# A change to a kernel

A Trainium2 kernel in raw Bass for eight cores. Each change is traced through the code before it is run; then its result is given, and at the end why.

## The inputs

From the reference program:

~~~python
kernel_name = 'mk_prb_d1_jaxref_2048_a8fe0f'
def setup_inputs(seed: int = 0):
    np.random.seed(seed)
    _w = jnp.asarray
    def _L0_attn_setup():
        import jax, jax.numpy as jnp
        import numpy as np
        D_MODEL = 2048
        N_HEADS = 16
        D_K = D_MODEL // N_HEADS
        EPS = 1e-06
        key = jax.random.key(seed)
        ks = jax.random.split(key, 9)
        s = 1.0 / np.sqrt(D_MODEL)
        return {'x': jax.random.normal(ks[0], (4, 4096, D_MODEL), dtype=jnp.float32), 'Wq': jax.random.normal(ks[1], (D_MODEL, D_MODEL), dtype=jnp.float32) * s, 'bq': jnp.zeros((D_MODEL,), dtype=jnp.float32), 'Wk': jax.random.normal(ks[2], (D_MODEL, D_MODEL), dtype=jnp.float32) * s, 'bk': jnp.zeros((D_MODEL,), dtype=jnp.float32), 'Wv': jax.random.normal(ks[3], (D_MODEL, D_MODEL), dtype=jnp.float32) * s, 'bv': jnp.zeros((D_MODEL,), dtype=jnp.float32), 'Wo': jax.random.normal(ks[4], (D_MODEL, D_MODEL), dtype=jnp.float32) * s, 'bo': jnp.zeros((D_MODEL,), dtype=jnp.float32)}
    _L0_attn_in = _L0_attn_setup()
    def _L0_ffn_setup():
        import jax, jax.numpy as jnp
        import numpy as np
        HIDDEN = 2048
        INTER = 5504
        LUT_SIZE = 16
        def _ghost_linear(x, idx, lut):
            w = lut[idx]
            return jnp.einsum('bsh,oh->bso', x, w)
        key = jax.random.key(seed)
        k_x, k_lut, k_g, k_u, k_d = jax.random.split(key, 5)
        x = jax.random.normal(k_x, (2, 4096, HIDDEN), dtype=jnp.float32)
        lut = jax.random.normal(k_lut, (LUT_SIZE,), dtype=jnp.float32) * 0.02
        gate_idx = jax.random.randint(k_g, (INTER, HIDDEN), 0, LUT_SIZE, dtype=jnp.int32)
        up_idx = jax.random.randint(k_u, (INTER, HIDDEN), 0, LUT_SIZE, dtype=jnp.int32)
        down_idx = jax.random.randint(k_d, (HIDDEN, INTER), 0, LUT_SIZE, dtype=jnp.int32)
        return {'x': x, 'lut': lut, 'gate_idx': gate_idx, 'up_idx': up_idx, 'down_idx': down_idx}
    _L0_ffn_in = _L0_ffn_setup()
    _d = {
        "L0_attn_x": _L0_attn_in["x"],
        "L0_attn_Wq": _L0_attn_in["Wq"],
        "L0_attn_bq": _L0_attn_in["bq"],
        "L0_attn_Wk": _L0_attn_in["Wk"],
        "L0_attn_bk": _L0_attn_in["bk"],
        "L0_attn_Wv": _L0_attn_in["Wv"],
        "L0_attn_bv": _L0_attn_in["bv"],
        "L0_attn_Wo": _L0_attn_in["Wo"],
        "L0_attn_bo": _L0_attn_in["bo"],
        "L0_ffn_lut": _L0_ffn_in["lut"],
        "L0_ffn_gate_idx": _L0_ffn_in["gate_idx"],
        "L0_ffn_up_idx": _L0_ffn_in["up_idx"],
        "L0_ffn_down_idx": _L0_ffn_in["down_idx"],
    }
    _x0 = _d["L0_attn_x"]
    _d["L0_attn_x"] = jax.random.normal(jax.random.fold_in(jax.random.key(seed), 1), (2, 4096, 2048), dtype=_x0.dtype)
    del _x0
    return _d
~~~

## The kernel

This version passes the check below. Parts that the changes do not touch are left out, as marked.

~~~python
import contextlib
import numpy as np
import ml_dtypes
import concourse.bass as bass
import concourse.mybir as mybir
from concourse.bass_utils import run_bass_kernel_spmd
F32 = mybir.dt.float32
BF16 = mybir.dt.bfloat16
I8 = mybir.dt.int8
I32 = mybir.dt.int32
U16 = mybir.dt.uint16
U8 = mybir.dt.uint8
AF = mybir.ActivationFunctionType
ALU = mybir.AluOpType
D = 2048
H = 16
S = 4096
T = 1024
NT = 32
OT = 8
FT = 6
DC = 16
IC = 43
NG = 2 * IC
NK = 3 * IC
NU = 4 * NT
NS = 3
WCH = 16
NW3 = 6
NVF = 6
LN_EPS = 1e-5
Z_EPS = 1e-6
def unit(u):
    if u < 4 * FT:
        return u % FT, u // FT
    return u // 4, u % 4
def first_unit(t):
    return t if t < FT else 4 * t
def vec_pairs(k):
    if k < 56:
        return 0 if k % 8 in (0, 3, 6) else 1
    if k < 64:
        return 1
    if k < 96:
        return 2 if k % 4 == 3 else 1
    return 1 if k % 4 == 3 else 2
def act_planes(k):
    return 8 - vec_pairs(k)
def ring_no(k, i):
    return 7 * k + (i - 1, i, i if i < VEC2 else i + 1)[vec_pairs(k)]
def min_needs(k, m):
    return PL0[k] + (m + 2, m + 1, m + 1 if m < VEC2 else m)[vec_pairs(k)]
# ... lines 53 to 56 left out
PL_ALL = PL0[NK]
# ... lines 58 to 60 left out
def planes_by_unit():
    out, n = [], 2
    for u in range(NU):
        if u >= 5:
            n += 2 if u < 7 else (4 if u % 5 == 0 else 3)
        out.append(n)
    return out
KW = 8
PL_A = planes_by_unit()
PL_Q = [PL_A[-1] + 13 * (g + 1) // 8 for g in range(2 * H)]
KS = 0
while PL0[KS + 2] <= PL_Q[-1]:
    KS += 2
PL_G = [PL_Q[-1] + 6 * (ic + 1) + (ic + 1) // 8 for ic in range(IC)]
PL_D = [PL_G[-1] + 43 + 46 * q for q in range(4)]
NCH = WCH + IC
NEV = NCH - 8 - (WCH - 1) + 1
def tile_at(planes):
    return max(k for k in range(NK + 1) if PL0[k] <= planes)
PRE_K = [tile_at(PL_G[-1]) + d for d in (2, 9, 16, 23)]
KA = tile_at(PL_A[NU - 7]) + 2
KF = tile_at(PL_Q[20])
KACT = tile_at(PL_G[IC - 4])
def gi_sync(k):
    return k < KW + 2 or KA <= k < KS + 2
def gi_act(k):
    return k >= KACT
def gi_count(k):
    return sum(1 for i in range(k % 2, k + 1, 2) if gi_sync(i) == gi_sync(k) and gi_act(i) == gi_act(k))
OIC = 4
def build():
    nc = bass.Bass("TRN2", target_bir_lowering=False, dynamic_dma_scratch_size=4096)
    xb = nc.dram_tensor("xb", [S, D], F32, kind="ExternalInput").ap()
    wk = nc.dram_tensor("wk", [4, 128, DC * 512], F32, kind="ExternalInput").ap()
    wv = nc.dram_tensor("wv", [4, 128, DC * 512], F32, kind="ExternalInput").ap()
    wq = nc.dram_tensor("wq", [4, 128, DC * 512], F32, kind="ExternalInput").ap()
    wo = nc.dram_tensor("wo", [4, 128, WCH * 512], F32, kind="ExternalInput").ap()
    bk = nc.dram_tensor("bk", [1, D], F32, kind="ExternalInput").ap()
    bv = nc.dram_tensor("bv", [128, D], F32, kind="ExternalInput").ap()
    xt = nc.dram_tensor("xt", [NT - FT, 128, D], F32, kind="ExternalInput").ap()
    bq = nc.dram_tensor("bq", [128, H], F32, kind="ExternalInput").ap()
    bo = nc.dram_tensor("bo", [128, D], F32, kind="ExternalInput").ap()
    gidx = nc.dram_tensor("gidx", [NK, 128, 2 * D], I8, kind="ExternalInput").ap()
    lut16 = nc.dram_tensor("lut16", [1, 16], F32, kind="ExternalInput").ap()
    dkc = nc.dram_tensor("dkc", [128, NT], F32, kind="ExternalInput").ap()
    epr = nc.dram_tensor("epr", [1, T], F32, kind="ExternalInput").ap()
    eye_in = nc.dram_tensor("eye_in", [128, 128], BF16, kind="ExternalInput").ap()
    y = nc.dram_tensor("y", [T, D], F32, kind="ExternalOutput").ap()
    wh = nc.dram_tensor("wh", [NK, 128, D], BF16, kind="Internal").ap()
    mrow = nc.dram_tensor("mrow", [NT - FT, 256], F32, kind="Internal").ap()
    rd = nc.dram_tensor("rd", [H, T], F32, kind="Internal").ap()
    es = contextlib.ExitStack()
    with es:
        def sb(stack, name, shape, dt):
            return stack.enter_context(nc.sbuf_tensor(name, shape, dt))
        def ps(name, shape, dt):
            return es.enter_context(nc.psum_tensor(name, shape, dt))
        def sem(name):
            return es.enter_context(nc.semaphore(name))
# ... lines 120 to 158 left out
        wk_bf = sb(esA, "wk_bf", [128, 4, DC, 512], BF16)
# ... lines 160 to 175 left out
        kfirst = sb(esS, "kfirst", [128, 8, 512], BF16)
# ... lines 177 to 188 left out
        QT = sb(esQ, "QT", [128, H, T], BF16)
# ... lines 190 to 219 left out
        xo = [sb(esD, f"xo{i}", [128, 512], F32) for i in range(4)] + xoB
        esD.close()
        wos = [wo_s0, wo_s1, wo_s2]
        kvb = [ps(f"kvb{i}", [128, 512], F32) for i in range(5)]
        pp = [ps(f"pp{i}", [128, 512], F32) for i in range(2)]
        with nc.psum_tensor("ps_t", [128, 8, 128], BF16) as ps_t:
# ... lines 226 to 234 left out
        dbank = [kvb[4], pp[0], pp[1], ps_o, kvb[0], kvb[1], kvb[2], kvb[3]]
# ... lines 236 to 272 left out
        s_k = sem("s_k")
        s_v = sem("s_v")
        s_kv = sem("s_kv")
        s_ke = sem("s_ke")
        s_ve = sem("s_ve")
# ... lines 278 to 306 left out
        s_ye = sem("s_ye")
        s_y = [sem(f"s_y{i}") for i in range(8)]
        def x_slot(t):
            return t % 4
        def x_round(t):
            return t // 4 + 1
        def xn_slot(t):
            return t % 3
        def xT(t, dc):
            if t < OT:
                return xown[:, dc, t * 128 : (t + 1) * 128]
            return xmid[t % 2][:, dc, :]
        def xT_half(t, g):
            return xown[:, g * 8 : (g + 1) * 8, t * 128 : (t + 1) * 128]
        def gi_sem(k):
            return (s_gia if gi_act(k) else s_gis if gi_sync(k) else s_gi)[k % 2]
        def dec_idx(eng, k):
            if k >= 2:
                eng.wait_ge(s_pl, PL0[k - 1])
                if vec_pairs(k - 2):
                    eng.wait_ge(s_mn, 7 * (k - 2) + (1, 1, VEC2 + 1)[vec_pairs(k - 2)])
            eng.dma_start(out=gi[k % 2][:], in_=gidx[k, :, :]).then_inc(gi_sem(k), 16)
        def dec_out(eng, k):
            eng.wait_ge(s_mn, 7 * (k + 1))
            eng.dma_start(out=wh[k, :, :], in_=wdec[k % 2][:].bitcast(BF16)).then_inc((s_whs if k < KS else s_wh)[k % 2], 16)
        def wh_done(eng, k):
            if k < KS:
                eng.wait_ge(s_whs[k % 2], 16 * (k // 2 + 1))
            else:
                eng.wait_ge(s_wh[k % 2], 16 * ((k - KS) // 2 + 1))
        rsc = []
        act_at = [0, 0]
        def dec_act(scalar, upto):
            while PL0[act_at[0]] + act_at[1] < min(upto, PL_ALL):
                k, i = act_at
                if i == 0:
                    scalar.wait_ge(s_e, k + 1)
                if i == 0 and vec_pairs(k) == 0:
                    if k >= 2:
                        wh_done(scalar, k - 2)
                    out = wdec[k % 2]
                else:
                    n = ring_no(k, i)
                    if n >= NS:
                        scalar.wait_ge(s_mn, n - NS + 1)
                    out = pln[n % NS]
                p = i if vec_pairs(k) else (i + 7) % 8
                scalar.activation(out[:], gi[k % 2][:].bitcast(BF16), AF.Abs, bias=bi8[:, p : p + 1],
                                  scale=rsc[p]).then_inc(s_pl, 1)
                if i == 0 and k + 1 < NK and gi_act(k + 1):
                    dec_idx(scalar, k + 1)
                act_at[1] += 1
                if act_at[1] == act_planes(k):
                    act_at[0], act_at[1] = k + 1, 0
        def dec_code(vector, k):
            w32 = gi[k % 2][:].bitcast(I32)
            vector.wait_ge(gi_sem(k), 16 * gi_count(k))
            vector.tensor_scalar(w32, w32, 0x0E010E01, 0x30003000, ALU.bitwise_and,
                                 ALU.bitwise_or).then_inc(s_e, 1)
        def pair_no(k):
            return 2 * PAIR0[k]
        def pair_xor(vector, k, i, w):
            vector.tensor_scalar(w[:].bitcast(I32), gi[k % 2][:].bitcast(I32), swi[:, i : i + 1], None,
                                 ALU.bitwise_xor).then_inc(s_pr, 1)
        def pair_pick(vector, i, w):
            vector.tensor_scalar(w[:], w[:], hi[:, i : i + 1], lo[:, i : i + 1], ALU.mult,
                                 ALU.max).then_inc(s_pr, 1)
        dve_at = [0]
        def dec_dve(vector, upto):
            while dve_at[0] < 7 * NK:
                k, m = divmod(dve_at[0], 7)
                need = min_needs(k, m)
                if need > upto:
                    return
                v, nxt = vec_pairs(k), vec_pairs(k + 1) if k + 1 < NK else 0
                w2 = pln[(7 * k + VEC2) % NS]
                if not (v == 2 and m == VEC2):
                    vector.wait_ge(s_pl, need)
                if m == 0:
                    if v:
                        vector.wait_ge(s_pr, pair_no(k) + 2)
                elif m in (1, 3) or (m == 2 and v < 2):
                    vector.drain()
                else:
                    vector.wait_ge(s_mn, 7 * k + m)
                vector.tensor_tensor(wdec[k % 2][:], wdec[k % 2][:], pln[(7 * k + m) % NS][:],
                                     ALU.min).then_inc(s_mn, 1)
                if v == 2 and m == 1:
                    vector.wait_ge(s_mn, 7 * k + 1)
                    pair_xor(vector, k, 6, w2)
                elif v == 2 and m == 2:
                    vector.wait_ge(s_pr, pair_no(k) + 3)
                    pair_pick(vector, 6, w2)
                elif m == 3 and k + 1 < NK:
                    dec_code(vector, k + 1)
                elif m == 4 and nxt:
                    vector.wait_ge(s_e, k + 2)
                    if k >= 1:
                        wh_done(vector, k - 1)
                    pair_xor(vector, k + 1, 7, wdec[(k + 1) % 2])
                elif m == 5 and nxt:
                    vector.wait_ge(s_pr, pair_no(k + 1) + 1)
                    pair_pick(vector, 7, wdec[(k + 1) % 2])
                dve_at[0] += 1
        def ln_root(scalar, t):
            scalar.wait_ge(s_var, t + 1)
            scalar.activation(sdev[:], mv[:, 1:2], AF.Sqrt, bias=lneps[:, 0:1]).then_inc(s_sq, 1)
        def ln_stats(vector, t):
            x_t = xts[x_slot(t)]
            vector.wait_ge(s_x[x_slot(t)], 16 * x_round(t))
            for c in range(4):
                vector.bn_stats(st6[:, c, :], x_t[:, c * 512 : (c + 1) * 512])
            vector.drain()
            vector.bn_aggr(mv[:], st6[:])
            vector.drain().then_inc(s_var, 1)
        def ln_scale(vector, t):
            vector.wait_ge(s_sq, t + 1)
            if t >= 2:
                vector.wait_ge(s_n1, t - 1)
            r = rstd[:, t % 2 : t % 2 + 1]
            vector.reciprocal(r, sdev[:])
            vector.drain()
            vector.scalar_tensor_tensor(nbias[:, t % 2 : t % 2 + 1], mv[:, 0:1], -1.0, r,
                                        ALU.mult, ALU.mult).then_inc(s_rs, 1)
        def ln_norm_lead(vector, t):
            x_t, xn = xts[x_slot(t)], xns[xn_slot(t)]
            if t >= 3:
                vector.wait_ge(s_t, 2 * (t - 2))
            vector.tensor_scalar(xn[:, 0:1024], x_t[:, 0:1024], mv[:, 0:1], rstd[:, t % 2 : t % 2 + 1],
                                 ALU.subtract, ALU.mult).then_inc(s_n0, 1)
        def ln_norm_act(scalar, t):
            x_t, xn = xts[x_slot(t)], xns[xn_slot(t)]
            scalar.wait_ge(s_rs, t + 1)
            if t >= 3:
                scalar.wait_ge(s_t, 2 * (t - 2))
            scalar.activation(xn[:, 1024:2048], x_t[:, 1024:2048], AF.Identity,
                              bias=nbias[:, t % 2 : t % 2 + 1],
                              scale=rstd[:, t % 2 : t % 2 + 1]).then_inc(s_n1, 1)
        def own_evict_a(scalar, t):
            scalar.wait_ge(s_t, 2 * t + 1)
            scalar.copy(xT_half(t, 0), ps_t[:]).then_inc(s_xa, 1)
        def own_evict_b(vector, t):
            vector.wait_ge(s_t, 2 * t + 2)
            vector.tensor_copy(xT_half(t, 1), ps_u).then_inc(s_xb, 1)
        def bias_mm(tensor, j):
            tensor.matmul(kfirst_bank[j][:], ones_r[:], bk_rowb[:, j * 512 : (j + 1) * 512],
                          start=True, stop=True).then_inc(s_bp, 1)
        def bias_evict(scalar, j):
            scalar.wait_ge(s_bp, j + 1)
            scalar.copy(bk_bf[:, j * 512 : (j + 1) * 512], kfirst_bank[j][:]).then_inc(s_be, 1)
        def own_pe(tensor, t):
            xn = xns[xn_slot(t)]
            for g in range(2):
                tensor.wait_ge(s_n1 if g else s_n0, t + 1)
                if t:
                    tensor.wait_ge(s_xb if g else s_xa, t)
                for c in range(8):
                    dc = g * 8 + c
                    i = tensor.transpose((ps_u if g else ps_t)[:, c, :],
                                         xn[:, dc * 128 : (dc + 1) * 128], eye_sb[:])
                i.then_inc(s_t, 1)
        def mid_load_half(sync, p, g):
            if p == FT and g == 0:
                sync.wait_ge(s_t, 2 * 4)
            else:
                sync.wait_ge(s_hs, 2 * (p - FT) + g)
            sync.dma_start(out=xh[:], in_=xb[p * 128 : (p + 1) * 128,
                                             g * 1024 : (g + 1) * 1024]).then_inc(s_xh, 16)
        def mid_load_xt(sync, p):
            if p == FT:
                sync.wait_ge(s_n0, 5)
                sync.wait_ge(s_n1, 5)
            else:
                sync.wait_ge(s_xc, p - FT)
            sync.dma_start(out=xtf[:], in_=xt[p - FT, :, :]).then_inc(s_xt, 16)
        def mid_row_out(sync, p):
            if p < OT:
                sync.wait_ge(s_ms, p - FT + 1)
            else:
                sync.wait_ge(s_var, p + 1)
            if p > FT:
                sync.wait_ge(s_md, 16 * (p - FT))
            if p < OT:
                sync.dma_start(out=mrw[:], in_=ms[:]).then_inc(s_mo, 16)
            else:
                sync.dma_start(out=mrw[:, 0:128], in_=mv[:, 0:1]).then_inc(s_mo, 16)
        def mid_row_put(sync, p):
            n = 256 if p < OT else 128
            sync.wait_ge(s_mo, 16 * (p - FT + 1))
            sync.dma_start(out=mrow[p - FT : p - FT + 1, 0:n], in_=mrw[:, 0:n]).then_inc(s_md, 16)
        def mid_row_in(sync, p):
            n = 256 if p < OT else 128
            sync.wait_ge(s_md, 16 * (p - FT + 1))
            sync.dma_start(out=mb[:, 0:n],
                           in_=mrow[p - FT : p - FT + 1, 0:n].to_broadcast([128, n])).then_inc(s_mb, 16)
        def mid_stats(vector, p, g):
            vector.wait_ge(s_xh, 16 * (2 * (p - FT) + g + 1))
            vector.bn_stats(st6[:, 2 * g, :], xh[:, 0:512])
            vector.bn_stats(st6[:, 2 * g + 1, :], xh[:, 512:1024]).then_inc(s_hs, 1)
            if g == 1:
                vector.drain()
                vector.bn_aggr(mv[:], st6[:])
                vector.drain().then_inc(s_var, 1)
        def mid_scale(vector, p):
# ... lines 511 to 517 left out
            if p >= OT + 2:
                vector.wait_ge(s_ve, first_unit(p - 1))
            vector.reciprocal(r, sdev[:])
            vector.drain()
# ... lines 522 to 538 left out
        def k_bank(u):
            if u < FT:
                return kfirst_bank[u]
            if u < FT + 3:
                return (ps_o, pp[0], kvb[4])[u - FT]
            return kvbank[(2 * (u - FT) - 4) % 3]
        def v_bank(u):
            if u < FT:
                return vfirst_bank[u]
            if u < FT + 3:
                return (pp[1], ps_o, pp[0])[u - FT]
            return kvbank[(2 * (u - FT) - 3) % 3]
        def k_buf(u):
            if u == FT + 2:
                return kfirst[:, 0, :]
            return kfirst[:, u, :] if u < FT else kbuf[u % 2][:]
        def v_buf(u):
            if u == FT + 2:
                return vfirst[:, 0, :, :]
            return vfirst[:, u, :, :] if u < FT else vbuf[u % 2][:]
        def k_first(tensor, u, c):
            if c == 0:
# ... lines 561 to 564 left out
                elif u == 5:
                    tensor.wait_ge(s_ke, 5)
                tensor.wait_ge(s_xa, u + 1)
            elif c == 2:
                tensor.wait_ge(s_xb, u + 1)
            if u == 0:
                tensor.wait_ge(s_wk0[c], 16)
            for dc in range(4 * c, 4 * c + 4):
                i = tensor.matmul(k_bank(u)[:], xT(u, dc), wk_bf[:, 0, dc, :],
                                  start=(dc == 0), stop=(dc == DC - 1))
            if c == 3:
                i.then_inc(s_k, 1)
        def v_first(tensor, u, c):
            if c == 0:
                if u < 3:
                    tensor.wait_ge(s_ke, u + 1)
                elif u == 4:
                    tensor.wait_ge(s_ke, 4)
                elif u == 5:
                    tensor.wait_ge(s_ve, 1)
            if u == 0:
                tensor.wait_ge(s_wv0[c], 16)
            for dc in range(4 * c, 4 * c + 4):
                i = tensor.matmul(v_bank(u)[:], xT(u, dc), wv_bf[:, 0, dc, :],
                                  start=(dc == 0), stop=(dc == DC - 1))
            if c == 3:
                i.then_inc(s_v, 1)
        def k_mm(tensor, u):
            t, j = unit(u)
            if u == FT + 2:
                tensor.wait_ge(s_xb, FT)
            elif u == FT + 3:
                tensor.wait_ge(s_ve, u - 2)
            elif u > FT + 3:
                tensor.wait_ge(s_ve, u - 1)
            if t >= FT and j == 0:
                tensor.wait_ge(s_xc, t - FT + 1)
            if t == 0 and j > 0:
                tensor.wait_ge(s_wk[j], 64)
            kb = k_bank(u)
            for dc in range(DC):
                i = tensor.matmul(kb[:], xT(t, dc), wk_bf[:, j, dc, :],
                                  start=(dc == 0), stop=(dc == DC - 1))
            i.then_inc(s_k, 1)
        def v_mm(tensor, u):
            t, j = unit(u)
            if t == 0 and j > 1:
                tensor.wait_ge(s_wv[j], 64)
            if FT < u < FT + 3:
                tensor.wait_ge(s_ke, u)
            elif u == FT + 3:
                tensor.wait_ge(s_ve, u - 1)
            elif u > FT + 3:
                tensor.wait_ge(s_ke, u)
            vp = v_bank(u)
            for dc in range(DC):
                if u == FT and dc % 4 == 0:
                    tensor.wait_ge(s_wv1[dc // 4], 16)
                i = tensor.matmul(vp[:], xT(t, dc), wv_bf[:, j, dc, :],
                                  start=(dc == 0), stop=(dc == DC - 1))
            i.then_inc(s_v, 1)
        def buf_free(eng, u):
            if u == FT + 2:
                eng.wait_ge(s_kv, 1)
            elif u > FT + 2:
                eng.wait_ge(s_kv, u - 1)
        def k_evict(vector, u):
            t, j = unit(u)
            kd, vd = k_buf(u), v_buf(u)
            vector.wait_ge(s_k, u + 1)
            buf_free(vector, u)
            if t < OT:
                vector.tensor_tensor(kd, k_bank(u)[:], bk_bf[:, j * 512 : (j + 1) * 512], ALU.add)
            else:
                vector.scalar_tensor_tensor(kd, k_bank(u)[:], mrs[:, t % 2 : t % 2 + 1],
                                            bk_bf[:, j * 512 : (j + 1) * 512], ALU.mult, ALU.add)
            if u < 4 * FT or j < 2:
                vector.tensor_copy(vd[:, :, 128], dk_sb[:, t : t + 1].to_broadcast([128, 4]))
            vector.drain()
            vector.tensor_scalar(kd, kd, 0.0, None, ALU.max).then_inc(s_ke, 1)
        def v_evict(scalar, u):
            scalar.wait_ge(s_v, u + 1)
            buf_free(scalar, u)
            if u == 0:
                scalar.wait_ge(s_dk, 16)
            t = unit(u)[0]
            sc = dk_sb[:, t : t + 1] if t < OT else mvs[:, t % 2 : t % 2 + 1]
            scalar.activation(v_buf(u)[:, :, 0:128], v_bank(u)[:].rearrange("p (a b) -> p a b", a=4),
                              AF.Copy, scale=sc).then_inc(s_ve, 1)
        def kv_mm(tensor, u):
            t, j = unit(u)
            kb, vb = k_buf(u), v_buf(u)
            tensor.wait_ge(s_ke, max(u + 1, FT))
            tensor.wait_ge(s_ve, max(u + 1, 4))
            for h4 in range(4):
                h = 4 * j + h4
                st, sp = t == 0 and h in (0, 3, 6, 9, 12), t == NT - 1
                lhs = kb[:, h4 * 128 : (h4 + 1) * 128]
                if h < 15:
                    i = tensor.matmul(kvb[h // 3][:, (h % 3) * 129 : (h % 3) * 129 + 129], lhs,
                                      vb[:, h4, :], start=st, stop=sp, skip_group_check=True)
                else:
                    tensor.matmul(kvb[0][:, 387:512], lhs, vb[:, h4, 0:125],
                                  start=st, stop=sp, skip_group_check=True)
                    i = tensor.matmul(kvb[1][:, 387:391], lhs, vb[:, h4, 125:129],
                                      start=st, stop=sp, skip_group_check=True)
            i.then_inc(s_kv, 1)
        def kv_evict(vector, h):
            vector.scalar_tensor_tensor(
                KV_sb[:, h, 0:128], bv_sb[:, h * 128 : (h + 1) * 128], ksum[:, h : h + 1],
                kvb[h // 3][:, (h % 3) * 129 : (h % 3) * 129 + 128], ALU.mult, ALU.add)
        def kv_evict_last(vector):
            vector.scalar_tensor_tensor(KV_sb[:, 15, 0:125], bv_sb[:, 1920:2045], ksum[:, 15:16],
                                        kvb[0][:, 387:512], ALU.mult, ALU.add)
            vector.scalar_tensor_tensor(KV_sb[:, 15, 125:128], bv_sb[:, 2045:2048], ksum[:, 15:16],
                                        kvb[1][:, 387:390], ALU.mult, ALU.add)
            vector.memset(ksx[:], 0.0)
            vector.drain()
            vector.tensor_copy(ksx[:].rearrange("p (j i) c -> p j (i c)", j=4)[:, :, 0:100:33],
                               ksum[:].rearrange("p (j i) -> p j i", j=4))
        def keep_busy(tensor, n):
            for _ in range(n):
                tensor.matmul(kvb[1][:, 0:128], eye_sb[:], eye_sb[:], start=True, stop=True)
        def z_mm(tensor):
            for h2 in range(2):
                for i in range(4):
                    for j in range(4):
                        h = 4 * j + i
                        mm = tensor.matmul(obank[h2][32 * j : 32 * j + 32, :], ksx[:, h, :],
                                           QT[:, h, h2 * 512 : (h2 + 1) * 512],
                                           start=(i == 0), stop=(i == 3))
                mm.then_inc(s_z, 1)
        def z_inv(vector):
            vector.wait_ge(s_ep, 16)
            for h2 in range(2):
                vector.wait_ge(s_z, h2 + 1)
                vector.tensor_tensor(rz[:, h2 * 512 : (h2 + 1) * 512], obank[h2][:],
                                     rz[:, h2 * 512 : (h2 + 1) * 512], ALU.add)
            vector.drain()
            vector.reciprocal(rz[:], rz[:]).then_inc(s_rz, 1)
        def rz_out(sync):
            sync.wait_ge(s_rz, 1)
            for j in range(4):
                sync.dma_start(out=rd[4 * j : 4 * j + 4, :], in_=rz[32 * j : 32 * j + 4, :]).then_inc(s_rd, 16)
        def rb_in(sync, h):
            if h == 0:
                sync.wait_ge(s_rd, 64)
            elif h >= 2:
                sync.wait_ge(s_oe, 2 * h - 2)
            sync.dma_start(out=rb[h % 2][:], in_=rd[h : h + 1, :].to_broadcast([128, T])).then_inc(s_rb[h % 2], 16)
        def o_mm(tensor, g):
            h, h2 = divmod(g, 2)
            if g < 2:
                tensor.wait_ge(s_rz, 1)
            else:
                tensor.wait_ge(s_oe, g - 1)
            tensor.matmul(obank[h2][:], KV_sb[:, h, :], QT[:, h, h2 * 512 : (h2 + 1) * 512],
                          start=True, stop=True).then_inc(s_ot, 1)
        def o_norm(vector, g):
            h, h2 = divmod(g, 2)
            vector.wait_ge(s_ot, g + 1)
            vector.wait_ge(s_rb[h % 2], 16 * (h // 2 + 1))
            vector.tensor_tensor(OTs[:, h, h2 * 512 : (h2 + 1) * 512], obank[h2][:],
                                 rb[h % 2][:, h2 * 512 : (h2 + 1) * 512], ALU.mult).then_inc(s_oe, 1)
        def wo_free(n):
            return NEV * (n // 2) + 1 + n % 2
        def w3_wait(eng, n):
            q, ic = divmod(4 * n + 3, IC)
            if ic < IC - 8:
                eng.wait_ge(s_ch, NEV * q + ic + 3)
            else:
                eng.wait_ge(s_d, 8 * (q + 1))
        with nc.Block() as blk:
            @blk.sync
            def _(sync):
# ... lines 740 to 760 left out
                for u in range(4, NU):
# ... lines 762 to 775 left out
                    if u == 124:
                        sync.wait_ge(s_xc, NT - FT)
                        sync.dma_start(out=bv_sb[:], in_=bv).then_inc(s_bv, 16)
                    while PL0[kd + 1] <= PL_A[u]:
# ... lines 780 to 783 left out
                    for p in range(FT, OT + 1):
                        if u == 4 * p - 10:
                            mid_load_half(sync, p, 0)
                        elif u == 4 * p - 7 and p < OT:
                            mid_load_half(sync, p, 1)
                            mid_load_xt(sync, p)
                        elif u == 4 * p - 5 and p < OT:
                            mid_row_out(sync, p)
                            mid_row_put(sync, p)
# ... lines 793 to 803 left out
                for k in range(3, NG):
# ... lines 805 to 813 left out
                    elif k == 9:
                        rb_in(sync, 0)
                    elif k % 4 == 3 and 1 <= (k - 7) // 4 < H:
                        rb_in(sync, (k - 7) // 4)
                n3 = 0
                for q in range(4):
# ... lines 820 to 822 left out
                    for t in range(8):
                        if q > 0:
                            sync.wait_ge(s_y[t], 16 * q)
                        sync.dma_start(out=xo[t][:],
                                       in_=xb[t * 128 : (t + 1) * 128,
                                              q * 512 : (q + 1) * 512]).then_inc(s_xo[t], 16)
                    last = IC - 2 if q == 3 else NW3 + (q * IC + IC - 8 - 4) // 4
                    while n3 < last:
                        if n3 >= NW3:
                            w3_wait(sync, n3 - NW3)
                        k = NG + n3
                        wh_done(sync, k)
                        sync.dma_start(out=w3r[n3 % NW3][:],
                                       in_=wh[k, :, :]).then_inc(s_w3[n3 % NW3], 16)
                        n3 += 1
                    for t in range(8):
                        sync.wait_ge(s_ye, 8 * q + t + 1)
                        sync.dma_start(out=y[t * 128 : (t + 1) * 128, q * 512 : (q + 1) * 512],
                                       in_=xo[t][:]).then_inc(s_y[t], 16)
                for t in range(8):
                    sync.wait_ge(s_y[t], 16 * 4)
            @blk.gpsimd
            def _(gpsimd):
                gpsimd.memset(ones_r[:], 1.0)
                gpsimd.memset(lneps[:], LN_EPS)
                for i in range(8):
                    gpsimd.memset(ebase[:, i : i + 1], float(2.0 ** (38 - 4 * i)))
                gpsimd.drain().then_inc(s_cst, 1)
                gpsimd.wait_ge(s_lut, 16)
                for c in range(4):
                    gpsimd.dma_start(out=wk_bf[:, 0, 4 * c : 4 * c + 4, :],
                                     in_=wk[0, :, c * 2048 : (c + 1) * 2048]).then_inc(s_wk0[c], 16)
                for c in range(4):
                    gpsimd.dma_start(out=wv_bf[:, 0, 4 * c : 4 * c + 4, :],
                                     in_=wv[0, :, c * 2048 : (c + 1) * 2048]).then_inc(s_wv0[c], 16)
                for j in range(1, 4):
# ... lines 859 to 863 left out
                    else:
                        gpsimd.wait_ge(s_kv, FT + 3)
                    for c in range(4):
                        gpsimd.dma_start(out=wk_bf[:, j, 4 * c : 4 * c + 4, :],
# ... lines 868 to 873 left out
                kd = KW
                for u in range(8, NU):
                    if u >= 124:
                        j = u - 124
                        gpsimd.wait_ge(s_k, u + 1)
                        for c in range(4):
                            gpsimd.dma_start(out=wq_bf[:, j, 4 * c : 4 * c + 4, :],
                                             in_=wq[j, :, c * 2048 : (c + 1) * 2048]).then_inc(s_wq[j], 16)
                    while kd < KS and PL0[kd + 1] <= PL_A[u]:
                        if not gi_sync(kd + 2):
                            dec_idx(gpsimd, kd + 2)
                        kd += 1
                for k in range(KS, NK):
                    if not gi_act(k + 2):
                        dec_idx(gpsimd, k + 2)
                    if k < NK - 2:
# ... lines 890 to 895 left out
                    for q in range(4):
                        c = k - PRE_K[q]
                        if q < 3 and 0 <= c < 4:
                            s = 2 * (q + 1) + c // 2
                            if s == 2:
# ... lines 901 to 905 left out
                        if PRE_K[q] <= k < PRE_K[q] + 4:
                            for t in (2 * (k - PRE_K[q]), 2 * (k - PRE_K[q]) + 1):
                                gpsimd.wait_ge(s_xo[t], 16 * (q + 1))
                                gpsimd.dma_start(out=xo[t][:], in_=bo[:, q * 512 : (q + 1) * 512],
                                                 accum_op=ALU.add).then_inc(s_pre[t], 16)
            @blk.scalar
            def _(scalar):
                for p in range(8):
                    rsc.append(scalar.alloc_register(f"rsc{p}"))
                scalar.wait_ge(s_lut, 16)
                scalar.copy(lut_b[:], lut_s[:]).then_inc(s_lb, 1)
                scalar.wait_ge(s_bk, 16)
                scalar.copy(bk_rowb[:], bk_row[:]).then_inc(s_br, 1)
                scalar.wait_ge(s_cst, 1)
                for t in range(4):
                    ln_root(scalar, t)
                    if t == 1:
                        bias_evict(scalar, 2)
                    ln_norm_act(scalar, t)
                    if t == 0:
                        bias_evict(scalar, 0)
                    own_evict_a(scalar, t)
                    if t < 2:
                        bias_evict(scalar, (1, 3)[t])
                scalar.wait_ge(s_sc8, 1)
                for p in range(8):
                    scalar.reg_load(rsc[p], sc8[0:1, p : p + 1].bitcast(I32))
                for t in (4, 5):
                    ln_root(scalar, t)
                    ln_norm_act(scalar, t)
                    own_evict_a(scalar, t)
                dec_act(scalar, PL_A[4])
                for u in range(FT):
                    v_evict(scalar, u)
                for u in range(FT, NU):
                    if u > 28 and u % 4 == 1 and u < NU - 4:
                        dec_act(scalar, PL_A[u - 1] + 1)
                        ln_root(scalar, u // 4 + 1)
                    elif u in range(4 * FT - 5, 4 * OT - 5, 4):
                        dec_act(scalar, PL_A[u - 1] + 1)
                        ln_root(scalar, (u + 5) // 4)
                    dec_act(scalar, PL_A[u])
                    v_evict(scalar, u)
                dec_act(scalar, PL_Q[-1])
                for ic in range(IC):
                    for h2 in range(2):
                        dec_act(scalar, PL_G[ic] - (4, 2)[h2])
                        scalar.wait_ge(s_g, 2 * ic + h2 + 1)
                        if ic > 0:
                            scalar.wait_ge(s_h, 2 * ic + h2 - 1)
                        scalar.activation(silu[h2][:], bank[(4 * ic + h2) % 6][:],
                                          AF.Silu).then_inc(s_si, 1)
                    dec_act(scalar, PL_G[ic])
                dec_act(scalar, PL_ALL)
            @blk.vector
            def _(vector):
                ln_stats(vector, 0)
                ln_scale(vector, 0)
                ln_norm_lead(vector, 0)
                for t in range(1, 4):
                    ln_stats(vector, t)
                    own_evict_b(vector, t - 1)
                    ln_scale(vector, t)
                    ln_norm_lead(vector, t)
                own_evict_b(vector, 3)
                vector.wait_ge(s_lp, 1)
                vector.tensor_copy(lutw[:], kvb[0][:, 0:16])
                vector.drain()
                vector.tensor_copy(patf[:], lutw[:].bitcast(U16))
                vector.drain()
                vector.tensor_scalar(patm[:], patf[:], 2048.0, None, ALU.is_lt)
                vector.drain()
                vector.scalar_tensor_tensor(patd[:], patf[:], 32768.0, patm[:], ALU.subtract, ALU.mult)
# ... lines 979 to 981 left out
                pr = patf[:].rearrange("p (a b) -> p a b", b=2)
                vector.tensor_tensor(sc8[:], pr[:, :, 0], pr[:, :, 1], ALU.add)
                vector.drain()
                vector.wait_ge(s_cst, 1)
                vector.scalar_tensor_tensor(bi8[:], sc8[:], -128.0, pr[:, :, 0], ALU.mult, ALU.subtract)
                vector.drain()
                vector.tensor_tensor(sc8[:], sc8[:], ebase[:], ALU.mult)
                vector.tensor_tensor(hi[:], pr[:, :, 0], pr[:, :, 1], ALU.max)
                vector.tensor_tensor(lo[:], pr[:, :, 0], pr[:, :, 1], ALU.min)
                vector.tensor_tensor(swf[:], pr[:, :, 0], pr[:, :, 1], ALU.is_gt)
# ... lines 992 to 996 left out
                for i in (6, 7):
                    vector.tensor_scalar(swi[:, i : i + 1], swt[:, i : i + 1],
                                         0x30003000 + i * 0x02000200, None, ALU.bitwise_or)
                vector.drain().then_inc(s_sc8, 1)
                vector.wait_ge(s_be, 4)
# ... lines 1002 to 1017 left out
                for u in range(FT, NU):
# ... lines 1019 to 1021 left out
                    for o in range(FT, OT):
# ... lines 1023 to 1026 left out
                        elif u == 4 * o - 5:
                            mid_scale(vector, o)
                    if u >= 27 and r == 3 and p + 1 < NT:
                        mid_stats(vector, p + 1, 0)
                    elif u >= 28 and p < NT:
                        if r == 0:
                            mid_stats(vector, p, 1)
# ... lines 1034 to 1041 left out
                for g in range(2 * H):
                    h, h2 = divmod(g, 2)
                    vector.wait_ge(s_q, g + 1)
                    vector.tensor_scalar(QT[:, h, h2 * 512 : (h2 + 1) * 512], qbank[g % 3][:],
                                         bq_sb[:, h : h + 1], 0.0, ALU.add, ALU.max).then_inc(s_qe, 1)
                    if g == 0:
                        vector.wait_ge(s_kv, NU)
                        for b in range(5):
                            vector.tensor_copy(
                                ksum[:, 3 * b : 3 * b + 3],
                                kvb[b][:, 0:387].rearrange("p (a b) -> p a b", a=3)[:, :, 128])
                        vector.tensor_copy(ksum[:, 15:16], kvb[1][:, 390:391])
                        vector.drain()
                        vector.wait_ge(s_bv, 16)
# ... lines 1056 to 1062 left out
                    if ic == 2:
                        z_inv(vector)
                    for h2 in range(2):
                        dec_dve(vector, PL_G[ic] - (3, 1)[h2])
                        vector.wait_ge(s_si, 2 * ic + h2 + 1)
                        vector.wait_ge(s_u, 2 * ic + h2 + 1)
                        vector.tensor_tensor(hT[:, ic, h2 * 512 : (h2 + 1) * 512], silu[h2][:],
                                             bank[(4 * ic + 2 + h2) % 6][:], ALU.mult).then_inc(s_h, 1)
                    if OIC <= ic < OIC + 2 * H:
                        o_norm(vector, ic - OIC)
                for q in range(4):
                    dec_dve(vector, PL_D[q] if q < 3 else PL_ALL)
                    for t in range(8):
                        vector.wait_ge(s_d, 8 * q + t + 1)
                        vector.wait_ge(s_pre[t], 16 * (q + 1))
                        vector.tensor_tensor(xo[t][:], dbank[t][:], xo[t][:], ALU.add).then_inc(s_ye, 1)
                        if t % 2:
                            dec_dve(vector, min(PL_D[q] + t, PL_ALL))
            @blk.tensor
            def _(tensor):
                tensor.wait_ge(s_lb, 1)
                tensor.wait_ge(s_cst, 1)
                tensor.matmul(kvb[0][:, 0:16], ones_r[:], lut_b[:], start=True, stop=True).then_inc(s_lp, 1)
                tensor.wait_ge(s_eye, 16)
                keep_busy(tensor, 24)
                tensor.wait_ge(s_br, 1)
                for j in range(4):
                    bias_mm(tensor, j)
                own_pe(tensor, 0)
                keep_busy(tensor, 28)
                own_pe(tensor, 1)
# ... lines 1094 to 1128 left out
                    v_first(tensor, 5, c)
                tensor.wait_ge(s_sc8, 1)
                for u in range(3):
                    kv_mm(tensor, u)
                k_mm(tensor, FT)
                for u in range(3, FT):
                    kv_mm(tensor, u)
                k_mm(tensor, FT + 1)
                k_mm(tensor, FT + 2)
                v_mm(tensor, FT)
                v_mm(tensor, FT + 1)
                kv_mm(tensor, FT)
                v_mm(tensor, FT + 2)
                kv_mm(tensor, FT + 1)
                for u in range(FT + 3, NU):
                    k_mm(tensor, u)
                    v_mm(tensor, u)
                    kv_mm(tensor, u - 1)
                tensor.wait_ge(s_ve, NU - 1)
                for h in range(H):
                    j, c0 = h // 4, (h % 4) * 128
                    if h % 4 == 0:
                        tensor.wait_ge(s_wq[j], 64)
                    for h2 in range(2):
                        g = 2 * h + h2
                        if g == 1:
                            tensor.wait_ge(s_ke, NU)
                        elif g == 2:
                            tensor.wait_ge(s_ve, NU)
                        elif g >= 3:
                            tensor.wait_ge(s_qe, g - 2)
                        for dc in range(DC):
                            i = tensor.matmul(qbank[g % 3][:], wq_bf[:, j, dc, c0 : c0 + 128],
                                              xown[:, dc, h2 * 512 : (h2 + 1) * 512],
                                              start=(dc == 0), stop=(dc == DC - 1))
                        i.then_inc(s_q, 1)
                        if g == 0:
                            kv_mm(tensor, NU - 1)
                tensor.wait_ge(s_kvs, 1)
                for ic in range(IC):
                    for m in range(2):
                        k = 2 * ic + m
                        tensor.wait_ge(s_wr[k % 3], 16 * (k // 3 + 1))
                        for h2 in range(2):
# ... lines 1173 to 1175 left out
                            if g >= 6:
                                pic, r = divmod(g - 6, 4)
                                tensor.wait_ge(s_si if r < 2 else s_h, 2 * pic + r % 2 + 1)
                            for dc in range(DC):
                                i = tensor.matmul(bank[g % 6][:], wring[k % 3][:, dc * 128 : (dc + 1) * 128],
                                                  xown[:, dc, h2 * 512 : (h2 + 1) * 512],
                                                  start=(dc == 0), stop=(dc == DC - 1))
                            i.then_inc(s_u if m else s_g, 1)
                    if ic == 1:
# ... lines 1185 to 1188 left out
                for q in range(4):
                    def mm(t, c):
                        if c < WCH:
                            s = 2 * q + c // 8
                            if c % 8 == 0:
                                tensor.wait_ge(s_wos[s % 3], 32 * (s // 3 + 1))
                            return tensor.matmul(dbank[t][:], OTs[:, c, t * 128 : (t + 1) * 128],
                                                 wos[s % 3][:, c % 8, :], start=(c == 0), stop=False,
                                                 skip_group_check=True)
                        ic = c - WCH
                        n3, r = divmod(q * IC + ic, 4)
# ... lines 1200 to 1211 left out
                    for t in range(8):
# ... lines 1213 to 1219 left out
                        else:
                            tensor.wait_ge(s_ye, 8 * (q - 1) + t + 1)
                        for c in range(8):
                            i = mm(t, c)
# ... lines 1224 to 1238 left out
_NC_CACHE = [None]
# ... lines 1240 to 1242 left out
    def f32(a):
        return np.ascontiguousarray(np.asarray(a, np.float32))
    def colblocks(w):
        wT = f32(np.asarray(w).T)
        return f32(wT.reshape(DC, 128, 4, 512).transpose(2, 1, 0, 3)).reshape(4, 128, DC * 512)
    def rows(b):
        return f32(np.broadcast_to(f32(b).reshape(1, D), (128, D)))
# ... lines 1250 to 1292 left out
~~~

## The check

Each version is built for the chip and then run in the instruction-level simulator with its race detector on. The run must end, and the outputs must be finite and agree with the reference within bounds. A version can fail by a data race, a semaphore race, a deadlock, NaN or inf, wrong values, a read of memory that it has not written, or a refusal by the build. The simulator fills memory that was never written with NaN and refuses most reads of bytes that still belong to an earlier tile.

## Change 1, to the kernel above

~~~diff
--- before.py
+++ after.py
@@ -589,7 +589,7 @@
                                   start=(dc == 0), stop=(dc == DC - 1))
             if c == 3:
                 i.then_inc(s_v, 1)
-        def k_mm(tensor, u):
+        def k_mm(tensor, u, kv=None):
             t, j = unit(u)
             if u == FT + 2:
                 tensor.wait_ge(s_xb, FT)
@@ -605,7 +605,10 @@
             for dc in range(DC):
                 i = tensor.matmul(kb[:], xT(t, dc), wk_bf[:, j, dc, :],
                                   start=(dc == 0), stop=(dc == DC - 1))
-            i.then_inc(s_k, 1)
+                if dc == DC - 1:
+                    i.then_inc(s_k, 1)
+                if kv is not None and dc % 4 == 3:
+                    kv_head(tensor, kv, dc // 4)
         def v_mm(tensor, u):
             t, j = unit(u)
             if t == 0 and j > 1:
@@ -651,24 +654,28 @@
             sc = dk_sb[:, t : t + 1] if t < OT else mvs[:, t % 2 : t % 2 + 1]
             scalar.activation(v_buf(u)[:, :, 0:128], v_bank(u)[:].rearrange("p (a b) -> p a b", a=4),
                               AF.Copy, scale=sc).then_inc(s_ve, 1)
-        def kv_mm(tensor, u):
+        def kv_head(tensor, u, h4):
             t, j = unit(u)
             kb, vb = k_buf(u), v_buf(u)
-            tensor.wait_ge(s_ke, max(u + 1, FT))
-            tensor.wait_ge(s_ve, max(u + 1, 4))
+            if h4 == 0:
+                tensor.wait_ge(s_ke, max(u + 1, FT))
+                tensor.wait_ge(s_ve, max(u + 1, 4))
+            h = 4 * j + h4
+            st, sp = t == 0 and h in (0, 3, 6, 9, 12), t == NT - 1
+            lhs = kb[:, h4 * 128 : (h4 + 1) * 128]
+            if h < 15:
+                i = tensor.matmul(kvb[h // 3][:, (h % 3) * 129 : (h % 3) * 129 + 129], lhs,
+                                  vb[:, h4, :], start=st, stop=sp, skip_group_check=True)
+            else:
+                tensor.matmul(kvb[0][:, 387:512], lhs, vb[:, h4, 0:125],
+                              start=st, stop=sp, skip_group_check=True)
+                i = tensor.matmul(kvb[1][:, 387:391], lhs, vb[:, h4, 125:129],
+                                  start=st, stop=sp, skip_group_check=True)
+            if h4 == 3:
+                i.then_inc(s_kv, 1)
+        def kv_mm(tensor, u):
             for h4 in range(4):
-                h = 4 * j + h4
-                st, sp = t == 0 and h in (0, 3, 6, 9, 12), t == NT - 1
-                lhs = kb[:, h4 * 128 : (h4 + 1) * 128]
-                if h < 15:
-                    i = tensor.matmul(kvb[h // 3][:, (h % 3) * 129 : (h % 3) * 129 + 129], lhs,
-                                      vb[:, h4, :], start=st, stop=sp, skip_group_check=True)
-                else:
-                    tensor.matmul(kvb[0][:, 387:512], lhs, vb[:, h4, 0:125],
-                                  start=st, stop=sp, skip_group_check=True)
-                    i = tensor.matmul(kvb[1][:, 387:391], lhs, vb[:, h4, 125:129],
-                                      start=st, stop=sp, skip_group_check=True)
-            i.then_inc(s_kv, 1)
+                kv_head(tensor, u, h4)
         def kv_evict(vector, h):
             vector.scalar_tensor_tensor(
                 KV_sb[:, h, 0:128], bv_sb[:, h * 128 : (h + 1) * 128], ksum[:, h : h + 1],
@@ -837,10 +844,14 @@
                         n3 += 1
                     for t in range(8):
                         sync.wait_ge(s_ye, 8 * q + t + 1)
+                        if q == 3 and t == 7:
+                            sync.dma_start(out=y[t * 128 : (t + 1) * 128, 1536:1792],
+                                           in_=xo[t][:, 0:256]).then_inc(s_y[t], 16)
+                            continue
                         sync.dma_start(out=y[t * 128 : (t + 1) * 128, q * 512 : (q + 1) * 512],
                                        in_=xo[t][:]).then_inc(s_y[t], 16)
                 for t in range(8):
-                    sync.wait_ge(s_y[t], 16 * 4)
+                    sync.wait_ge(s_y[t], 16 * (5 if t == 7 else 4))
             @blk.gpsimd
             def _(gpsimd):
                 gpsimd.memset(ones_r[:], 1.0)
@@ -957,6 +968,8 @@
                                           AF.Silu).then_inc(s_si, 1)
                     dec_act(scalar, PL_G[ic])
                 dec_act(scalar, PL_ALL)
+                scalar.wait_ge(s_ye, 33)
+                scalar.dma_start(out=y[896:1024, 1792:2048], in_=xo[7][:, 256:512]).then_inc(s_y[7], 16)
             @blk.vector
             def _(vector):
                 ln_stats(vector, 0)
@@ -1075,6 +1088,11 @@
                     for t in range(8):
                         vector.wait_ge(s_d, 8 * q + t + 1)
                         vector.wait_ge(s_pre[t], 16 * (q + 1))
+                        if q == 3 and t == 7:
+                            for c in (0, 256):
+                                vector.tensor_tensor(xo[t][:, c : c + 256], dbank[t][:, c : c + 256],
+                                                     xo[t][:, c : c + 256], ALU.add).then_inc(s_ye, 1)
+                            continue
                         vector.tensor_tensor(xo[t][:], dbank[t][:], xo[t][:], ALU.add).then_inc(s_ye, 1)
                         if t % 2:
                             dec_dve(vector, min(PL_D[q] + t, PL_ALL))
@@ -1141,9 +1159,9 @@
                 v_mm(tensor, FT + 2)
                 kv_mm(tensor, FT + 1)
                 for u in range(FT + 3, NU):
-                    k_mm(tensor, u)
+                    k_mm(tensor, u, u - 2 if u > FT + 3 else None)
                     v_mm(tensor, u)
-                    kv_mm(tensor, u - 1)
+                kv_mm(tensor, NU - 2)
                 tensor.wait_ge(s_ve, NU - 1)
                 for h in range(H):
                     j, c0 = h // 4, (h % 4) * 128
~~~

### Trace

1. The hunks, in order:
- `k_mm` gains `kv=None`. The `s_k` increment moves inside the loop at `dc == DC - 1`, and `kv_head(tensor, kv, dc // 4)` follows each dc of 3, 7, 11, 15.
- `kv_mm` is split into `kv_head(u, h4)`, touching `kvb`, `s_ke`, `s_ve`, `s_kv`, `k_buf`, `v_buf`.
- Sync's last store (q=3, t=7) is cut to columns 1536:1792, and the final wait on `s_y[7]` becomes 80.
- Scalar gains a wait `s_ye` >= 33 and a store of `xo[7][:, 256:512]`.
- Vector splits the q=3, t=7 add in two, each with an `s_ye` increment.
- The tensor loop calls `k_mm(u, u - 2)` for u > 9, drops `kv_mm(u - 1)`, and ends with `kv_mm(NU - 2)`.

2. Is every unit accumulated once? Units 0 to 7 are called before the loop. u=9 passes None, u=10 carries 8, u=11 carries 9, and u=127 carries 125. Then `kv_mm(126)` follows, and `kv_mm(127)` follows Q group g=0. One `s_kv` increment each, at h4 3, gives 128, which meets `vector.wait_ge(s_kv, NU)`. Nothing is lost or doubled.

3. Do the values survive? Order 8, 9, ..., 127 is kept. `st` holds only at t == 0, units 0, 6, 12, 18. The start at h=3 (u=0) clears `kvb[1]`. Heads 4 and 5 at u=6 find clear bits and overwrite, and the later start flags hit the same banks in the same order as before. Head 15 has j=3, h4=3. It writes two pieces, and the increment sits on the second. Sums match.

4. Does interleaving break the k group? `kb` accumulates with start at dc 0, while the heads write `kvb`. The zero region of a start is one bank on the written quadrants (Trainium skill, PSUM page), so disjoint banks do not touch each other. Is `kb` ever a `kvb` bank when a head is interleaved? `k_bank(8)` is `kvb[4]`, but `k_mm(8)` has no kv argument. From u=10 it is `kvbank[...]`, whose definition is left out. The waits fit `ps_o`, `pp[0]`, `pp[1]`: k 9 waits for V eviction 6 (`pp[1]`), v 9 for V eviction 7 (`ps_o`), k 10 for V eviction 8 (`pp[0]`). `kvbank` already had to be separate from the live kv sums. `k_bank(8)` in `kvb[4]` is evicted before v 9 (`s_ke` >= 9 is asked by the kv 8 head and by v 9's neighbours), and the first kv write there is u=18.

5. Does a cycle of waits arise at the first trips? PE order is k9, v9, k10 with kv 8, v10, k11 with kv 9.
- k10 asks `s_ve` >= 9, which is V eviction 8; its `buf_free` asks `s_kv` >= 1.
- The head of kv 8 asks `s_ke` >= 9 and `s_ve` >= 9. K eviction 8 asks `s_k` >= 9 and `s_kv` >= 1.
- v10 asks `s_ke` >= 10. K eviction 9 asks `s_k` >= 10 and `s_kv` >= 8, which is kv 7, already issued.
- K eviction 10 asks `s_kv` >= 9, met at the end of k10.
- k11 asks `s_ve` >= 10. V eviction 9 asks `s_kv` >= 8.

Each demand points backwards on the PE queue.

6. A middle trip, u=60: k60 asks `s_ve` >= 59 (eviction 58, which asks kv 56, placed in k58). The head asks `s_ke` >= 59. v60 asks `s_ke` >= 60 (eviction 59, `s_kv` >= 58, so kv 57, placed in k59). K eviction 60 asks kv 58, in k60. The last trip, u=127: v127 asks `s_ke` >= 127 (eviction 126, kv 124, in k126). Both evictions 127 ask `s_kv` >= 126, so kv 125, in k127. Then `kv_mm(126)` asks 127 on both semaphores, met by evictions 126. No cycle.

7. Could a buffer be overwritten before the delayed read? kv 58 reads `kbuf[0]` and `vbuf[0]`. The next writers, evictions 60, both begin with `buf_free` at `s_kv` >= 59, and that increment sits on kv 58's last matmul; the 128th column is written after the same wait. From u = 24 on, for j >= 2 the column stays from the same t. Unit 8 lives in `kfirst[:, 0, :]`. Gpsimd's `gpsimd.wait_ge(s_kv, FT + 3)` is 9, still kv 8's completion, and still earlier than `k_mm(12)` and `k_mm(18)`, which need wk blocks 2 and 3. Its new predecessors are v9 and k10's wait on V eviction 8, which kv 8 required anyway. That closes it.

8. The `s_k` increment now precedes head 3 of kv u-2. Its users are K eviction u and the `wq_bf` load at u >= 124. The former carries its own `s_kv` wait. The latter takes over weights block j, whose last read is `k_mm(124 + j)`, complete when the increment fires. The Tensor page says matmuls complete in program order. The exact memory under `wq_bf` is left out, but a count of s_k never promised kv u-1.

9. Bank rotation is unchanged: k11 overwrites the bank of v9 after `s_ve` >= 10; v11 that of k10 after `s_ke` >= 11. Before g=0 the `s_ve` >= 127 wait remains, and g=1 and g=2 keep theirs. `mid_center`, part of `mid_scale` and parts of the kernel are left out; no printed line of theirs waits on `s_kv` earlier than computed.

10. Output tail: `s_ye` reaches 24 after q=2, 31 after t=6 of q=3, then 32 for columns 0:256 and 33 for 256:512. Vector is a strict FIFO, so 32 means the first half. Sync waits 8*3+7+1 = 32 and reads only 0:256, while Vector may be writing 256:512: disjoint bytes. Scalar waits 33 and reads the rest. The `y` slices are 1536:1792 and 1792:2048, on rows 896:1024. PE waits on `s_ye` reach at most 24.

11. `s_y[7]`: three stores give 48, two more give 80, which the final wait asks in full, so a partial mixture cannot meet it. Could Scalar's increment help meet the earlier wait of 48? Scalar's store follows `s_ye` 33, which follows `s_pre[7]` 64, `s_xo[7]` 64 and Sync's load issued after the wait for 48. Ordered.

12. Vector's `continue` skips `dec_dve(vector, ...)`, but `dec_dve(vector, PL_ALL)` ran at the start of q=3. For k=128, `vec_pairs` is 2 and the last need is PL0+6, with six planes: equal to `PL_ALL`. Nothing remained. Operands: one PSUM fp32 input, one SBUF input, an in-place SBUF output, and the bank is finished at `s_d` >= 32. Scalar may issue DMAs, and its `dec_act` work precedes the wait, so nobody awaits it there.

13. The riskiest new access is the one-trip-later read of `kbuf`/`vbuf` by the interleaved heads; `buf_free` with `s_kv` >= u-1 closes it. The split store is closed by 32, 33 and 80. The remainder of doubt lies in left-out lines. The forecast is a pass.

Verdict before the run: it passes the check (chance of passing: 90 in 100).

### Result

The version passed the check. It also gave the right result on a Trainium2 chip.

## Why change 1 passed

A near version failed with a data race:

~~~text
RaceCondition: Single-core race (core 0)
WRITE(wk_bf) without proper synchronization with prior op WRITE(kfirst) which is DVE instruction #108, but this WRITE is only synchronized with DVE instructions through #101. The current op is SDMA packets on SWDGE queue 0 (qPoolDynamic) engines 0,1,2,3,4,5,6,7,8,9,10,11,12,13,14,15 (#24 on engine 0).
[cut]
~~~

From that version to this one:

~~~diff
--- before.py
+++ after.py
@@ -1160,5 +1160,5 @@
                 kv_mm(tensor, FT + 1)
                 for u in range(FT + 3, NU):
-                    k_mm(tensor, u, u - 2)
+                    k_mm(tensor, u, u - 2 if u > FT + 3 else None)
                     v_mm(tensor, u)
                 kv_mm(tensor, NU - 2)
~~~

The place most likely to break is the meaning of an `s_kv` count once the heads move into `k_mm`. In the passing version `kv_mm` covers units 0 to 7 before the loop. `u - 2 if u > FT + 3 else None` gives u=9 nothing, so unit 8 is first issued inside `k_mm(10)`. `s_kv` = 9 is therefore unit 8's last matmul. Its first head waits for `s_ke` >= 9, which is Vector's eviction of unit 8 into `kfirst[:, 0, :]`. Pool's `gpsimd.wait_ge(s_kv, FT + 3)` thus orders the later `wk_bf` load after that write.

The near version passed `u - 2` at u=9 too, so unit 7 ran twice: `kv_mm(FT + 1)` brought `s_kv` to 8 and the heads inside `k_mm(9)` brought it to 9. Pool was released without unit 8's eviction. The message reports exactly this: a Pool-queue write of `wk_bf` ordered with DVE only through #101, against the `kfirst` write #108. That #108 is unit 8's eviction, and which `wk_bf` block is loaded, is likely; neither is named.

The rule comes from the code: `s_kv` must equal the units finished. Unit 7 would also be added twice and the later `buf_free` waits met one unit early; neither is shown by a run.

The trace in hindsight. Step 2 decided it: "u=9 passes None", each unit once, 128 increments. The counts in steps 5 to 7 are right, and step 7 names the wait of 9 as "still kv 8's completion". Step 7 is false where it lists v9 among the "new predecessors" of that increment: in the old loop `v_mm(tensor, 9)` already stood before `kv_mm(tensor, 8)`, so what is new in front of it is `k_mm(10)` with its wait. It tested only whether that wait could block, not that the load covers `kfirst` bytes; the message shows the overlap.

Step 4 is false in "evicted before v 9 (`s_ke` >= 9 is asked by the kv 8 head and by v 9's neighbours)". `v_mm(9)` waits for `s_ve` >= 8, `k_mm(9)` for 7 and `k_mm(10)` for 9, also on `s_ve`. The kv 8 head, which comes after v9 as `kv_mm(8)` did before the change, is the first on the PE queue to ask `s_ke` >= 9. It still precedes unit 18's write to `kvb[4]`.

Left-out lines: `kvbank` in step 4, the load's branch in step 7, the memory of `wq_bf` in step 8. The pass settles these for the simulator.

To carry over. When a counted step is moved to another loop trip, list which unit each increment stands for on the first trips, and check every wait on that count, including a DMA load that reuses the memory of a buffer those units used.
